# A change to a kernel

A Trainium2 kernel in raw Bass. Each change is traced through the code before it is run; then its result is given, and at the end why.

## The inputs

From the reference program:

~~~python
kernel_name = 'mk_decoder_postln_d2_seqx_r8_79bf08'
~~~

The reference program's inputs, by name, type and shape:

~~~text
x: float32 [16, 128, 256]
ctx_2048: float32 [16, 128, 256]
fside_S2_0: float32 [128]
L0_attn_w_attn: float32 [768, 256]
L0_attn_b_attn: float32 [768]
L0_attn_w_proj: float32 [256, 256]
L0_attn_b_proj: float32 [256]
L0_xattn_ssm_kernel: float32 [16, 256]
L0_xattn_D: float32 [16]
L0_ffn_W_g: float32 [1024, 256]
L0_ffn_W_u: float32 [1024, 256]
L0_ffn_W_d: float32 [256, 1024]
L1_attn_W_in: float32 [256, 1288]
L1_attn_conv_w: float32 [4, 768]
L1_attn_conv_b: float32 [768]
L1_attn_dt_bias: float32 [8]
L1_attn_A_log: float32 [8]
L1_attn_D: float32 [8]
L1_attn_norm_scale: float32 [512]
L1_attn_W_out: float32 [512, 256]
L1_xattn_k: float32 [16, 256]
L1_ffn_w_gate: float32 [1024, 256]
L1_ffn_w_up: float32 [1024, 256]
L1_ffn_w_down: float32 [256, 1024]
~~~

## The kernel

This version passes the check below. Parts that the changes do not touch are left out, as marked.

~~~python
from collections import namedtuple
from contextlib import ExitStack
import numpy as np
import concourse.bass as bass
from concourse import mybir
F32 = mybir.dt.float32
BF16 = mybir.dt.bfloat16
ALU = mybir.AluOpType
ACT = mybir.ActivationFunctionType
AX = mybir.AxisListType
P = 128
B, S, D = 16, 128, 256
# ... lines 13 to 15 left out
HM, J = 16, 8
# ... lines 17 to 19 left out
def upto(eng, sem, value):
    if not (isinstance(value, int) and value <= 0):
        eng.wait_ge(sem, value)
# ... lines 23 to 26 left out
def interleave(first, n_first, second, n_second, start):
    for i in range(max(n_first, start + n_second)):
        if i < n_first:
# ... lines 30 to 40 stand in the diff
        self.whole = ExitStack()
        self.scope = self.whole
        self.side = "left"
# ... lines 44 to 55 left out
def attention(ch, T, d, s):
# ... lines 57 to 66 left out
    mask = ch.sb("at_mask", [P, 2, S], BF16)
# ... lines 68 to 93 left out
    def sync(sp):
# ... lines 95 to 109 left out
        for dst, src in ((T["wgu0_low"], d["wgu0"][:, 0, :]), (T["wgu0_high"], d["wgu0"][:, 1, :].rearrange("p (a w) -> p a w", a=2)),
                         (T["wd0"][:, :, :], d["wd0"]), (T["toep"][:, :, :], d["toep0"]), (T["CTXT"][:, :, :], d["ctxT"]),
                         (T["mixD"][:, :], d["mixD"].partition_broadcast(P)), (T["tri"][:, :], d["tri"])):
            sp.dma_start(dst, src).then_inc(s["later_in"], 16)
        sp.wait_ge(s["later_in"], 112)
    def tensor(pe):
# ... lines 116 to 217 left out
        def x_turn(n):
# ... lines 219 to 250 left out
    def scalar(act):
        act.wait_ge(s["value_in"], 48)
        nc.scalar.copy(identb[:, :], ident[:, :])
        nc.scalar.copy(mask[:, :, :], maskf[:, :, :]).then_inc(s["consts"], 1)
        def keep_p(n, t):
# ... lines 256 to 284 left out
        def keep_x(n):
            if not 0 <= n < B:
                return
            act.wait_ge(s["x_made"], n + 1)
            nc.scalar.copy(XT[:, :, tok(n)], b1[:, 0:D].rearrange("p (c s) -> p c s", c=C)).then_inc(s["x_kept"], 1)
# ... lines 290 to 301 left out
    def vector(dve):
# ... lines 303 to 328 left out
        def sums(n):
            if not 0 <= n < B:
                return
            dve.wait_ge(s["back_made"], n + 1)
            nc.vector.reciprocal(RC[n % 2][:, :], b2[:, :].rearrange("p (h e) -> p h e", h=H0)[:, :, HD0]).then_inc(s["sum_inv"], 1)
# ... lines 334 to 340 left out
        def residual(n):
            if not 0 <= n < B:
                return
            dve.wait_ge(s["proj_made"], n + 1)
            dve.wait_ge(s["res_ready"], n + 1)
            nc.vector.tensor_tensor(Y[n % 3][:, :], b0[:, 0:D], XR[n % 2][:, :], ALU.add).then_inc(s["proj_kept"], 1)
        def stats(n):
            if not 0 <= n < B:
                return
            dve.wait_ge(s["proj_kept"], n + 1)
            nc.vector.bn_stats(ST[n % 2][:, :], Y[n % 3][:, :]).then_inc(s["stats1"], 1)
        def aggregate(n):
            if not 0 <= n < B:
                return
            held(dve, s["stats1"], n + 1, T["dve_passed"])
            nc.vector.bn_aggr(MV[n % 3][:, :], ST[n % 2][:, :]).then_inc(s["stats2"], 1)
        def norm_x(n):
            if not 0 <= n < B:
                return
            norm(dve, nc, Y[n % 3], X[:, n, :], MV[n % 3], RS[n % 2], s["rstd"], s["ln_done"], n)
# ... lines 361 to 380 left out
    def gpsimd(pool):
# ... lines 382 to 392 left out
        def residual(n):
# ... lines 394 to 400 left out
        def rstd(n):
            if not 0 <= n < B:
                return
            inv_std(pool, nc, T, MV[n % 3], VE[n % 2], RS[n % 2], T["eps5"], s["stats2"], s["eps_added"], s["rstd"], n)
        def step(i):
# ... lines 406 to 412 left out
            if i == 8:
                pool.wait_ge(s["later_in"], 112)
# ... lines 415 to 422 left out
def inv_std(pool, nc, T, mv, ve, rs, eps, stats, eps_added, rstd, b):
    pool.wait_ge(stats, b + 1)
    nc.gpsimd.tensor_tensor(ve[:, :], mv[:, 1:2], eps[:, :], ALU.add).then_inc(eps_added, 1)
    pool.wait_ge(eps_added, b + 1)
    nc.gpsimd.tensor_tensor(rs[:, :], ve[:, :], T["mhalf"][:, :], ALU.pow).then_inc(rstd, 1)
def norm(dve, nc, y, xn, mv, rs, rstd, ln_done, b):
    dve.wait_ge(rstd, b + 1)
    nc.vector.tensor_scalar(xn, y[:, :], mv[:, 0:1], rs[:, :], ALU.subtract, ALU.mult).then_inc(ln_done, 1)
HB, NI = B // 2, 2 * HM
def mixer(ch, T, d, s, before, name, toep, skip, banks):
# ... lines 433 to 439 left out
    def head(t):
        return t[:, :, :].rearrange("p c (b h j) -> p c h b j", b=B, h=HM)
    def sync(sp):
        if skip:
            sp.wait_ge(before["x_kept"], B)
            sp.wait_ge(before["diag_made"], HM)
# ... lines 446 to 448 left out
        else:
            sp.wait_ge(before["y1_made"], B)
# ... lines 451 to 477 left out
    def gpsimd(pool):
        def step(n):
            h, a = divmod(n, HM)
            if skip and n == 12:
                pool.wait_ge(before["x_kept"], B)
# ... lines 483 to 485 left out
            if not skip and a == 0:
                pool.wait_ge(before["x_kept"], HB * (h + 1))
# ... lines 488 to 494 left out
    def tensor(pe):
        def step(n):
            a = n % HM
            if skip and n == 0:
                pe.wait_ge(before["shifted"], 4 * B)
            if skip and n == 2:
                pe.wait_ge(before["back_kept"], B)
                pe.wait_ge(before["ct_kept"], B)
            if not skip and n == 0:
                pe.wait_ge(before["tapped"], CC * NG)
                pe.wait_ge(before["sz_made"], 4 * NG)
            if not skip and n == 1:
                pe.wait_ge(before["xs_kept"], B)
            if not skip and n == 2:
                pe.wait_ge(before["cbm_made"], B)
                pe.wait_ge(before["y1_made"], B)
# ... lines 511 to 516 left out
            if skip and n == 24:
# ... lines 518 to 521 left out
    def vector(dve):
        def times_q(n):
            h, a = divmod(n, HM)
            if skip and a == 0:
                dve.wait_ge(before["x_kept"], HB * (h + 1))
            dve.wait_ge(s["conved"], n + 1)
            upto(dve, s["reduced"], n - 1)
            for c in range(C):
                q = head(qt)[:, c, a, bass.ts(h, HB), :].unsqueeze(2).broadcast_to([P, HB, J, J])
                nc.vector.tensor_tensor(PR[n % 2][:, c, :, :].rearrange("p (b j) i -> p b j i", b=HB),
                                        bY[n % 3][c][:, :].rearrange("p (b j i) -> p b j i", b=HB, j=J), q, ALU.mult).then_inc(s["multed"], 1)
        def add_up(n):
            h, a = divmod(n, HM)
            dve.wait_ge(s["multed"], 2 * n + 2)
            if skip and n == HM:
                dve.wait_ge(s["signed"], 1)
            if not skip and n == 0:
                dve.wait_ge(before["y_made"], B)
                dve.wait_ge(before["args_made"], B)
            nc.vector.tensor_reduce(head(MIX)[:, :, a, bass.ts(h, HB), :], PR[n % 2][:, :, :, :].rearrange("p c (b j) i -> p c b j i", b=HB),
                                    op=ALU.add, axis=AX.X).then_inc(s["reduced"], 1)
        def step(n):
            times_q(n)
            if n:
                add_up(n - 1)
            if skip and n == 25:
                dve.wait_ge(s["totalled"], 1)
                nc.vector.tensor_scalar(T["wscale"][:, :], banks[0][:, 0:3], 1.0 / (FF * D), 1e-5, ALU.mult, ALU.max).then_inc(s["scales"], 1)
                dve.wait_ge(s["scales"], 1)
# ... lines 551 to 557 stand in the diff
        self.eng, self.sem, self.n = eng, sem, n
    def start(self, item):
        self.item, self.j = item, 0
# ... lines 561 to 565 left out
def ffn0(ch, T, d, s):
# ... lines 567 to 572 left out
    ST, MV, VE, RS = two("st", [P, 6]), two("mv", [P, 2]), two("ve", [P, 1]), two("rs", [P, 1])
# ... lines 574 to 580 left out
    def sync(sp):
# ... lines 582 to 585 left out
        for dst, src in later:
            sp.dma_start(dst, src).then_inc(s["later_in"], 16)
        sp.wait_ge(s["later_in"], 16 * len(later))
    def tensor(pe):
        def mix_turn(n):
            if not 0 <= n < B:
                return
            upto(pe, s["summed"], n)
            upto(pe, s["x_kept"], n - 9)
# ... lines 595 to 609 left out
        def gate(n, k):
# ... lines 611 to 613 left out
            upto(pe, s[f"silu{k}_made"], n)
# ... lines 615 to 623 left out
        def p_turn(n, k):
# ... lines 625 to 633 left out
        def down(n, k):
# ... lines 635 to 643 left out
        def x_turn(n):
# ... lines 645 to 647 left out
            pe.wait_ge(s["summed"], min(n + 10, B))
            upto(pe, s["x_kept"], n)
# ... lines 650 to 652 left out
        def step(i):
            mix_turn(i)
            gate(i - 3, 1)
            p_turn(i - 4, 0)
            p_turn(i - 4, 1)
            up(i - 3, 1)
            up(i - 3, 0)
            gate(i - 3, 0)
            x_turn(i - 9)
# ... lines 662 to 668 stand in the diff
                return
            act.wait_ge(s["q_turned"], n + 1)
            upto(act, s["u0_made"], n - 1)
            upto(act, s["g0_made"], n - 1)
            nc.scalar.copy(QT[n % 2][:, :, :], bQT[:, 0:D].rearrange("p (c s) -> p c s", c=C)).then_inc(s["q_kept"], 1)
        def silu(n, k):
            if not 0 <= n < B:
                return
            act.wait_ge(s[f"g{k}_made"], n + 1)
            act.wait_ge(s["inv_made"], n + 1)
            upto(act, s[f"p{k}_made"], n - 1)
            nc.scalar.activation(SL[n % 2][:, bass.ts(k, 512)], bG[k][:, :], ACT.Silu, scale=INV[n % 4][:, :]).then_inc(s[f"silu{k}_made"], 1)
        def keep_p(n, k):
# ... lines 682 to 686 left out
        def keep_x(n):
            if not 0 <= n < B:
                return
            act.wait_ge(s["x_turned"], n + 1)
            nc.scalar.copy(XT[:, :, tok(n)], b5[:, 0:D].rearrange("p (c s) -> p c s", c=C)).then_inc(s["x_kept"], 1)
        def step(i):
            keep_q(i)
            keep_p(i - 1, 0)
            keep_p(i - 1, 1)
# ... lines 696 to 702 stand in the diff
                return
            dve.wait_ge(s["mix_turned"], n + 1)
            nc.vector.tensor_tensor(Y[n % 2][:, :], b5[:, 0:D], X[:, n, :], ALU.add).then_inc(s["summed"], 1)
        def stats(n):
            if not 0 <= n < B:
                return
            dve.wait_ge(s["summed"], n + 1)
            nc.vector.bn_stats(ST[n % 2][:, :], Y[n % 2][:, :]).then_inc(s["stats1"], 1)
        def aggregate(n):
            if not 0 <= n < B:
                return
            upto(dve, s["va"], n - 1)
            held(dve, s["stats1"], n + 1, T["dve_passed"])
            nc.vector.bn_aggr(MV[n % 2][:, :], ST[n % 2][:, :]).then_inc(s["stats2"], 1)
        def norm_x(n):
            if not 0 <= n < B:
                return
            norm(dve, nc, Y[n % 2], X[:, n, :], MV[n % 2], RS[n % 2], s["rstd"], s["normed"], n)
# ... lines 721 to 744 left out
        def multiply(n, k):
            if not 0 <= n < B:
                return
            dve.wait_ge(s[f"silu{k}_made"], n + 1)
# ... lines 749 to 752 left out
        def add_down(n):
# ... lines 754 to 757 left out
        def stats3(n):
# ... lines 759 to 763 left out
            nc.vector.bn_aggr(MV3[n % 2][:, :], ST3[n % 2][:, :]).then_inc(s["stats3"], 1)
        def norm_out(n):
# ... lines 766 to 768 left out
        def step(i):
            add_x(i)
            quantise(i - 2)
            norm_out(i - 5)
            multiply(i - 3, 0)
            multiply(i - 3, 1)
            stats(i)
            norm_x(i - 1)
            peak(i - 1)
            add_down(i - 4)
            step_size(i - 1)
# ... lines 780 to 786 stand in the diff
                return
            inv_std(pool, nc, T, MV[n % 2], VE[n % 2], RS[n % 2], T["eps5"], s["stats2"], s["eps_added"], s["rstd"], n)
        def rstd3(n):
            if not 0 <= n < B:
                return
            inv_std(pool, nc, T, MV3[n % 2], VE3[n % 2], RS3[n % 2], T["eps5"], s["stats3"], s["eps_added3"], s["rstd3"], n)
        def rms(n):
# ... lines 794 to 796 left out
            pool.wait_ge(s["rstd"], n + 1)
# ... lines 798 to 811 left out
        def step(i):
            rstd(i)
            rms(i)
            rstd3(i - 3)
            step_back(i)
        return step
    return Stage(sync, tensor, scalar, vector, gpsimd)
NH, HP = 8, 64
DI = NH * HP
CC = (DI + 2 * P) // P
def late_tiles(ch, T):
    for n, shape in (("win", [P, C, DI + CC * P]), ("wout", [P, 4, D]), ("ns", [P, 4]), ("cw", [P, CC, 4]), ("cb", [P, CC]), ("dcol", [P, 4]),
# ... lines 824 to 838 left out
GB = 2
GS_ = GB * S
NG = B // GB
UNITS = [("x", r) for r in range(CC)] + [("z", r) for r in range(4)]
NU = len(UNITS)
def state_space(ch, T, d, s, before):
# ... lines 845 to 853 left out
    XC, SZ = two("xc", [P, CC, GS_]), two("sz", [P, 4, GS_])
# ... lines 855 to 857 left out
    Y, ST, MV, VE, RS = two("y", [P, D]), two("st", [P, 6]), two("mv", [P, 2]), two("ve", [P, 1]), two("rs", [P, 1])
    bT, bCB, bX0, bX1, bX2, bY, bXT, bO = T["banks"]
    bX = [bX0, bX1, bX2]
    row_in = [ch.sem(f"ss_row_in{k}") for k in range(2)]
    X, XT, DT, CUM, ident, tri, win, wout, cw, cb, dcol = (T[n] for n in ("X", "XT", "DT", "CUM", "ident", "tri", "win", "wout", "cw", "cb", "dcol"))
    ea = ch.sb("dt_ea", [P, NH])
    dtf = ch.sb("dt_f", [P, 512])
    du, de, dt_, dr, dz, dz2, dp, dm, da = (ch.sb(f"dt_{n}", [P, B, NH]) for n in "u e t r z z2 p m a".split())
    cumt = ch.sb("dt_cumt", [P, S])
    dt_made, dt_kept, dt_turned, dt_exped, math, pre, cum_made, cum_kept, cum_out, wout_made = (
        ch.sem(f"dt_{n}") for n in "made kept turned exped math pre cum_made cum_kept cum_out wout_made".split())
    def sync(sp):
        sp.wait_ge(cum_kept, 1)
        sp.dma_start(T["cum_rows"], cumt[:, :]).then_inc(cum_out, 16)
        sp.wait_ge(cum_out, 16)
        for a in range(B):
            upto(sp, s["args_made"], a - 1)
# ... lines 875 to 886 stand in the diff
            mm.then_inc(dt_turned, 1)
        def unit(g, n):
            if not 0 <= g < NG:
                return
            kind, r = UNITS[n]
            if n == 0:
                pe.wait_ge(before["x_kept"], GB * (g + 1))
            if g == 0 and n == 0:
                pe.wait_ge(before["later_in"], 160)
            if g == 0 and n < 3:
                pe.wait_ge(before[("silu1_made", "p1_made", "p0_made")[n]], B)
            back = NU * g + n - len(bX)
            if back >= 0:
                if UNITS[back % NU][0] == "x":
                    pe.wait_ge(s["tapped"], CC * (back // NU) + back % NU + 1)
                else:
                    pe.wait_ge(s["sz_made"], 4 * (back // NU) + back % NU - CC + 1)
            off = DI + P * r if kind == "x" else P * r
            for h in range(C):
                m = nc.tensor.matmul(bX[(NU * g + n) % 3][:, 0:GS_], win[:, h, off:off + P], XT[:, h, bass.ts(g, GS_)], start=(h == 0), stop=(h == C - 1))
            m.then_inc(s["unit_made"], 1)
        def x_back(n):
# ... lines 909 to 915 left out
        def c_times_b(n):
# ... lines 917 to 921 left out
            if n == 0:
                pe.wait_ge(cum_kept, 2)
            nc.tensor.matmul(bCB[:, 0:S], xc[:, 4, t], xc[:, 5, t], start=True, stop=True).then_inc(s["cb_made"], 1)
        def scan(n):
# ... lines 926 to 929 left out
            pe.wait_ge(s["m_made"], n + 1)
            for h in range(NH):
# ... lines 932 to 943 stand in the diff
                return
            pe.wait_ge(s["y2_made"], n + 1)
            upto(pe, s["out_free"], n)
            if n == 0:
                pe.wait_ge(wout_made, 4)
# ... lines 949 to 980 stand in the diff
            x_back(GB * (i - 1))
            unit(i, 4)
            square_sum(GB * (i - 2))
            unit(i, 5)
            x_back(GB * (i - 1) + 1)
            unit(i, 6)
            c_times_b(GB * (i - 1) + 1)
            unit(i, 7)
            out_product(GB * (i - 2))
            unit(i, 8)
# ... lines 991 to 1002 stand in the diff
            if not 0 <= g < NG:
                return
            act.wait_ge(s["unit_made"], NU * g + r + 1)
# ... lines 1006 to 1009 left out
            nc.scalar.activation(XC[g % 2][:, r, :], bX[(NU * g + r) % 3][:, 0:GS_], ACT.Identity, scale=cw[:, r, 3:4],
                                 bias=cb[:, r:r + 1]).then_inc(s["tap3_made"], 1)
        def gate(g, r):
            if not 0 <= g < NG:
                return
            act.wait_ge(s["unit_made"], NU * g + CC + r + 1)
            if r == 0:
                upto(act, s["y2_made"], GB * (g - 1))
            nc.scalar.activation(SZ[g % 2][:, r, :], bX[(NU * g + CC + r) % 3][:, 0:GS_], ACT.Silu).then_inc(s["sz_made"], 1)
        def silu(g):
            if not 0 <= g < NG:
                return
            act.wait_ge(s["tapped"], CC * g + CC)
            nc.scalar.activation(XC[g % 2][:, :, :], XC[g % 2][:, :, :], ACT.Silu).then_inc(s["xc_made"], 1)
        def keep_xs(n):
            if not 0 <= n < B:
                return
            act.wait_ge(s["xs_turned"], n + 1)
            upto(act, s["xdt_made"], n - 1)
            nc.scalar.copy(XS[n % 2][:, :], bXT[:, :]).then_inc(s["xs_kept"], 1)
        def floor(n):
            if not 0 <= n < B:
                return
            act.wait_ge(s["args_made"], n + 1)
            nc.scalar.activation(LA[n % 2][:, :, :], LA[n % 2][:, :, :], ACT.Relu).then_inc(s["floored"], 1)
        def decay(n):
            if not 0 <= n < B:
                return
            act.wait_ge(s["floored"], n + 1)
            nc.scalar.activation(LA[n % 2][:, :, :], LA[n % 2][:, :, :], ACT.Exp, scale=-1.0).then_inc(s["exped"], 1)
        def square(n):
            if not 0 <= n < B:
                return
            act.wait_ge(s["y2_made"], n + 1)
            upto(act, s["ss_made"], n - 1)
            nc.scalar.activation(SQ[n % 2][:, :, :], Y2[n % 2][:, :, :], ACT.Square).then_inc(s["sq_made"], 1)
        def keep_x(n):
            if not 0 <= n < B:
                return
# ... lines 1049 to 1076 stand in the diff
            square(GB * (i - 2) + 1)
            gate(i, 1)
# ... lines 1079 to 1106 stand in the diff
            chain(nc.vector.tensor_tensor(dz[:, :, :], de[:, :, :], dr[:, :, :], ALU.mult))
            chain(nc.vector.tensor_tensor(dz2[:, :, :], dz[:, :, :], dz[:, :, :], ALU.mult))
            chain(nc.vector.tensor_scalar(dp[:, :, :], dz2[:, :, :], 1.0 / 15, None, ALU.mult))
            for n in (13, 11, 9, 7, 5, 3):
                chain(nc.vector.scalar_tensor_tensor(dp[:, :, :], dp[:, :, :], 1.0 / n, dz2[:, :, :], ALU.add, ALU.mult))
            chain(nc.vector.scalar_tensor_tensor(dt_[:, :, :], dp[:, :, :], 1.0, dz[:, :, :], ALU.add, ALU.mult))
            chain(nc.vector.scalar_tensor_tensor(DT[:, :, :], dt_[:, :, :], 2.0, dm[:, :, :], ALU.mult, ALU.add))
            ec = ea[:, :].unsqueeze(1).broadcast_to([P, B, NH])
            chain(nc.vector.scalar_tensor_tensor(da[:, :, :], DT[:, :, :], -1.0, ec, ALU.mult, ALU.mult))
        def taps(g, r):
            if not 0 <= g < NG:
                return
            u = CC * g + r
            bank = bX[(NU * g + r) % 3][:, 0:GS_].rearrange("p (b s) -> p b s", b=GB)
# ... lines 1121 to 1129 left out
        def mask(n):
            if not 0 <= n < B:
                return
            dve.wait_ge(s["cb_made"], n + 1)
            nc.vector.tensor_tensor(CBM[n % 2][:, :], bCB[:, 0:S], tri[:, :], ALU.mult).then_inc(s["cbm_made"], 1)
        def matrix(n):
            if not 0 <= n < B:
                return
            dve.wait_ge(s["exped"], n + 1)
            dve.wait_ge(s["cbm_made"], n + 1)
            nc.vector.tensor_tensor(LA[n % 2][:, :, :], LA[n % 2][:, :, :], CBM[n % 2][:, :].unsqueeze(1).broadcast_to([P, NH, S]),
                                    ALU.mult).then_inc(s["m_made"], 1)
        def add_skip(n):
            if not 0 <= n < B:
                return
            dve.wait_ge(s["y_made"], n + 1)
            dve.wait_ge(s["xds_made"], n + 1)
            nc.vector.tensor_tensor(Y1[n % 2][:, :, :], bY[:, :].rearrange("p (r s) -> p r s", r=4), XDS[n % 2][:, :, :], ALU.add).then_inc(s["y1_made"], 1)
        def gated(n):
            if not 0 <= n < B:
                return
            dve.wait_ge(s["y1_made"], n + 1)
            dve.wait_ge(s["sz_made"], 4 * (n // GB) + 4)
            upto(dve, s["out_made"], n - 1)
            upto(dve, s["sq_made"], n - 1)
            nc.vector.tensor_tensor(Y2[n % 2][:, :, :], Y1[n % 2][:, :, :], SZ[(n // GB) % 2][:, :, tok(n % GB)], ALU.mult).then_inc(s["y2_made"], 1)
        def variance(n):
            if not 0 <= n < B:
                return
            dve.wait_ge(s["ss_made"], n + 1)
            upto(dve, s["ry_made"], n - 1)
            nc.vector.tensor_scalar(VY[n % 2][:, :], bT[:, D:D + 1], 1.0 / DI, 1e-5, ALU.mult, ALU.add).then_inc(s["vy_made"], 1)
        def residual(n):
            if not 0 <= n < B:
                return
            dve.wait_ge(s["out_made"], n + 1)
            dve.wait_ge(s["ry_made"], n + 1)
            upto(dve, s["normed"], n - 1)
            nc.vector.scalar_tensor_tensor(Y[n % 2][:, :], bO[:, 0:D], RY[n % 2][:, :], X[:, n, :], ALU.mult, ALU.add).then_inc(s["out_free"], 1)
        def stats(n):
            if not 0 <= n < B:
                return
            dve.wait_ge(s["out_free"], n + 1)
            nc.vector.bn_stats(ST[n % 2][:, :], Y[n % 2][:, :]).then_inc(s["stats1"], 1)
        def aggregate(n):
            if not 0 <= n < B:
                return
            held(dve, s["stats1"], n + 1, T["dve_passed"])
            nc.vector.bn_aggr(MV[n % 2][:, :], ST[n % 2][:, :]).then_inc(s["stats2"], 1)
        def norm_x(n):
            if not 0 <= n < B:
# ... lines 1181 to 1196 stand in the diff
            gated(GB * (i - 2) + 1)
            variance(GB * (i - 2))
            stats(GB * (i - 3) + 1)
            taps(i, 5)
            matrix(GB * (i - 1))
            mask(GB * (i - 1) + 1)
            aggregate(GB * (i - 3) + 1)
            norm_x(GB * (i - 3))
            matrix(GB * (i - 1) + 1)
            add_skip(GB * (i - 1))
            residual(GB * (i - 2))
            variance(GB * (i - 2) + 1)
            stats(GB * (i - 2))
            gated(GB * (i - 1))
            norm_x(GB * (i - 3) + 1)
# ... lines 1212 to 1223 stand in the diff
        for r_ in range(4):
            nc.gpsimd.tensor_scalar(T["wout"][:, r_, :], T["wout"][:, r_, :], T["ns"][:, r_:r_ + 1], None, ALU.mult).then_inc(wout_made, 1)
        def args(n):
# ... lines 1227 to 1230 left out
            if n == 0:
                pool.wait_ge(cum_kept, 2)
            upto(pool, s["y_made"], n - 1)
            nc.gpsimd.tensor_tensor(LA[k][:, :, :], CUM[:, bass.ts(n, NH)].unsqueeze(2).broadcast_to([P, NH, S]), ROW[k][:, :, :],
                                    ALU.subtract).then_inc(s["args_made"], 1)
        def root(n):
            if not 0 <= n < B:
                return
            pool.wait_ge(s["vy_made"], n + 1)
            upto(pool, s["out_free"], n - 1)
            nc.gpsimd.tensor_tensor(RY[n % 2][:, :], VY[n % 2][:, :], T["mhalf"][:, :], ALU.pow).then_inc(s["ry_made"], 1)
        def add_squares(n):
# ... lines 1243 to 1249 left out
        def skip(n):
# ... lines 1251 to 1253 left out
            if n == 0:
                pool.wait_ge(before["downed"], B)
# ... lines 1256 to 1258 left out
        def x_dt(n):
            if not 0 <= n < B:
                return
            held(pool, s["xs_kept"], n + 1, T["pool_passed"])
            upto(pool, s["y_made"], n - 1)
            nc.gpsimd.tensor_tensor(XDT[n % 2][:, :].rearrange("p (h e) -> p h e", h=NH), XS[n % 2][:, :].rearrange("p (h e) -> p h e", h=NH),
                                    DT[:, n, :].unsqueeze(2).broadcast_to([P, NH, HP]), ALU.mult).then_inc(s["xdt_made"], 1)
        def rstd(n):
            if not 0 <= n < B:
                return
            inv_std(pool, nc, T, MV[n % 2], VE[n % 2], RS[n % 2], T["eps5"], s["stats2"], s["eps_added"], s["rstd"], n)
        def step(i):
            args(GB * i)
            root(GB * (i - 2) + 1)
            args(GB * i + 1)
            add_squares(GB * (i - 1))
            skip(GB * i)
            x_dt(GB * i)
            rstd(GB * (i - 2))
            x_dt(GB * i + 1)
            root(GB * (i - 1))
# ... lines 1280 to 1286 stand in the diff
    def two(name, shape, dt=F32, n=2):
        return [ch.sb(f"f1_{name}{k}", shape, dt) for k in range(n)]
    bo, had, ws32 = (T[n] for n in ("bo", "had", "ws32"))
# ... lines 1290 to 1293 left out
    SL, H, H2 = two("silu", [P, FF]), two("h", [P, FF]), two("hmix", [P, FF])
# ... lines 1295 to 1297 left out
    ST, MV, VE, RS, NR = two("st", [P, 6]), two("mv", [P, 2]), two("ve", [P, 1]), two("rs", [P, 1]), two("nr", [P, 1])
# ... lines 1299 to 1304 left out
    names = ("consts mix_turned skip_made skip_free summed stats1 stats2 eps_added rstd offset normed peaks inv_made scaled shifted "
# ... lines 1306 to 1308 left out
             "stats31 stats3 eps_added3 rstd3 offset3 o_made skip_in").split()
# ... lines 1310 to 1320 left out
    def tensor(pe):
        def mix_turn(n):
            if not 0 <= n < B:
                return
            upto(pe, s["summed"], n)
# ... lines 1326 to 1328 left out
        def skip(n):
            if not 0 <= n < B:
                return
            pe.wait_ge(s["skip_in"], n + 1)
            nc.tensor.matmul(b5[:, D:2 * D], bo[:, :], E[n % 2][:, :], start=True, stop=True).then_inc(s["skip_made"], 1)
# ... lines 1334 to 1345 left out
        def gate(n, k):
# ... lines 1347 to 1392 left out
        def down(n):
# ... lines 1394 to 1396 left out
            pe.wait_ge(s["summed"], min(n + 8, B))
# ... lines 1398 to 1416 left out
    def scalar(act):
        act.wait_ge(s["consts"], 1)
        def norm_x(n):
            if not 0 <= n < B:
                return
            act.wait_ge(s["offset"], n + 1)
            nc.scalar.activation(X[:, n, :], Y[n % 2][:, :], ACT.Identity, scale=RS[n % 2][:, :], bias=NR[n % 2][:, :]).then_inc(s["normed"], 1)
# ... lines 1424 to 1429 left out
        def silu(n, k):
            if not 0 <= n < B:
                return
            act.wait_ge(s[f"g{k}_made"], n + 1)
            act.wait_ge(s["gs_made"], n + 1)
            upto(act, s[f"h{k}_made"], n - 1)
            nc.scalar.activation(SL[n % 2][:, bass.ts(k, 512)], bG[k][:, :], ACT.Silu, scale=GS[n % 4][:, :]).then_inc(s[f"silu{k}_made"], 1)
# ... lines 1437 to 1461 left out
        def norm_out(n):
# ... lines 1463 to 1481 left out
    def vector(dve):
# ... lines 1483 to 1494 left out
        def add_mix(n):
# ... lines 1496 to 1500 left out
            nc.vector.tensor_tensor(Y[n % 2][:, :], b5[:, 0:D], U2[n % 2][:, :], ALU.add).then_inc(s["summed"], 1)
        def stats(n):
            if not 0 <= n < B:
                return
            dve.wait_ge(s["summed"], n + 1)
            nc.vector.bn_stats(ST[n % 2][:, :], Y[n % 2][:, :]).then_inc(s["stats1"], 1)
        def aggregate(n):
            if not 0 <= n < B:
                return
            upto(dve, s["offset"], n - 1)
            held(dve, s["stats1"], n + 1, T["dve_passed"])
            nc.vector.bn_aggr(MV[n % 2][:, :], ST[n % 2][:, :]).then_inc(s["stats2"], 1)
# ... lines 1513 to 1539 left out
        def multiply(n, k):
            if not 0 <= n < B:
                return
            dve.wait_ge(s[f"silu{k}_made"], n + 1)
# ... lines 1544 to 1571 left out
        def add_down(n):
# ... lines 1573 to 1578 left out
        def stats3(n):
# ... lines 1580 to 1583 left out
        def aggregate3(n):
# ... lines 1585 to 1588 left out
            nc.vector.bn_aggr(MV3[n % 2][:, :], ST3[n % 2][:, :]).then_inc(s["stats3"], 1)
# ... lines 1590 to 1610 left out
    def gpsimd(pool):
# ... lines 1612 to 1615 left out
        def first(n):
# ... lines 1617 to 1652 left out
        def rstd(n):
            if not 0 <= n < B:
                return
            k = n % 2
            inv_std(pool, nc, T, MV[k], VE[k], RS[k], T["eps5"], s["stats2"], s["eps_added"], s["rstd"], n)
            pool.wait_ge(s["rstd"], n + 1)
            nc.gpsimd.tensor_scalar(NR[k][:, :], MV[k][:, 0:1], RS[k][:, :], -1.0, ALU.mult, ALU.mult).then_inc(s["offset"], 1)
# ... lines 1660 to 1681 left out
F0 = ("later_in mix_turned summed stats1 stats2 eps_added rstd normed peaks scaled shifted q_made q_turned q_kept "
      "g0_made g1_made u0_made u1_made silu0_made silu1_made p0_made p1_made p0_turned p1_turned p0_kept p1_kept "
      "downed down_free stats31 stats3 eps_added3 rstd3 normed3 x_turned x_kept va vb vc rstd2 inv_made").split()
SS = ("ones_set unit_made tap3_made tap tapped xc_made xs_turned xs_kept xds_made xdt_made cb_made cbm_made args_made floored exped m_made "
      "sz_made y_made y1_made y2_made sq_made sq_half sq_added ss_made vy_made ry_made out_made out_free stats1 stats2 "
      "eps_added rstd normed x_turned x_kept").split()
M1 = "kv_made conved multed reduced staged_in".split()
def program(nc, d, out):
    ch = Chip(nc)
    with ch.whole:
        T = {n: ch.sb(n, s, t) for n, s, t in (
# ... lines 1693 to 1696 left out
            ("wscale", [P, 3], F32), ("DT", [P, B, 8], F32), ("CUM", [P, S], F32), ("tri", [P, P], F32),
# ... lines 1698 to 1705 left out
        def tiles(f, *a, side="left", keep=None):
            ch.side = side
            with ExitStack() as own:
                ch.scope = own
                made = f(ch, T, *a)
                if keep is not None:
# ... lines 1712 to 1718 left out
        with ExitStack() as group:
            sa, sm = sems("at_", AT), sems("m0_", M0)
            m0 = tiles(mixer, d, sm, sa, "m0", T["toep"], True, G[4:8] + G[2:4], keep=group)
            at = tiles(attention, d, sa)
            tiles(staging_tiles)
            start, na = B + 2, B + 8
            with nc.Block() as block:
                @block.sync
                def _(sp):
                    at.sync(sp)
                    m0.sync(sp)
                @block.tensor
                def _(pe):
                    interleave(at.tensor(pe), na, m0.tensor(pe), NI, start)
                @block.scalar
                def _(act):
                    step = at.scalar(act)
                    for i in range(na):
                        step(i)
# ... lines 1738 to 1744 stand in the diff
        done()
        with ExitStack() as last:
            with ExitStack() as group:
                sf, ss, sm = sems("f0_", F0), sems("ss_", SS), sems("m1_", M1)
                tiles(late_tiles, keep=group)
                st = tiles(state_space, d, ss, sf, keep=group)
# ... lines 1751 to 1757 stand in the diff
                        f0.sync(sp)
                        st.sync(sp)
# ... lines 1760 to 1786 stand in the diff
                @block.sync
                def _(sp):
# ... lines 1789 to 1804 stand in the diff
    import concourse.bacc as _bacc
    from concourse import mybir as _mybir
    from concourse.bass_utils import run_bass_kernel_spmd as _run
# ... lines 1808 to 1827 left out
    lay = {
# ... lines 1829 to 1851 left out
        "tri": _np.triu(_np.ones((128, 128), _np.float32)),
# ... lines 1853 to 1873 left out
~~~

## The check

Each version is built for the chip and then run in the instruction-level simulator with its race detector on. The run must end, and the outputs must be finite and agree with the reference within bounds. A version can fail by a data race, a semaphore race, a deadlock, NaN or inf, wrong values, a read of memory that it has not written, or a refusal by the build. The simulator fills memory that was never written with NaN and refuses most reads of bytes that still belong to an earlier tile. The race detector takes semaphore waits and drains, with what follows from them, as order. Queue order serves between TensorE's matmuls and transposes, except in the row-tile case below; on another engine it does not order a compute instruction's write after an earlier compute instruction's read, whatever the distance. It also counts as data races, when nothing orders them, two engines on one PSUM bank and 32-partition quadrant, reads included; two matmuls from different row tiles of one tiling mode into one bank and quadrant; and two Pool instructions in which different Q7 cores both read or both write the same 16 partitions, the cores being counted from each operand's start partition. A wait on an engine's compute instruction covers its earlier compute instructions. Most reads of SBUF or PSUM bytes last written under another tensor's name are refused, padding included.

## Change 1, to the kernel above

~~~diff
--- before.py
+++ after.py
@@ -30,11 +30,9 @@
             first(i)
         if i >= start:
             second(i - start)
-def run(step, n):
-    for i in range(n):
+def run(step, first, stop):
+    for i in range(first, stop):
         step(i)
-def step_from(step, first):
-    return lambda i: step(first + i)
 class Chip:
     def __init__(self, nc):
         self.nc = nc
@@ -551,7 +549,7 @@
                 nc.vector.reciprocal(T["inv_w"][:, :], T["wscale"][:, :]).then_inc(s["scales"], 1)
             if n == NI - 1:
                 add_up(n)
-        return step
+        return step, times_q, add_up
     return Stage(sync, tensor, scalar, vector, gpsimd)
 class Chain:
     def __init__(self, eng, sem, n):
@@ -662,7 +660,7 @@
             down(i - 4, 0)
             q_turn(i - 2)
             down(i - 4, 1)
-        return step
+        return step, p_turn, down, x_turn
     def scalar(act):
         def keep_q(n):
             if not 0 <= n < B:
@@ -696,7 +694,7 @@
             silu(i, 1)
             silu(i, 0)
             keep_x(i - 6)
-        return step
+        return step, keep_p, keep_x
     def vector(dve):
         def add_x(n):
             if not 0 <= n < B:
@@ -780,7 +778,7 @@
             stats3(i - 4)
             aggregate(i)
             lift(i - 1)
-        return step
+        return step, add_down, stats3, norm_out
     def gpsimd(pool):
         def rstd(n):
             if not 0 <= n < B:
@@ -875,12 +873,13 @@
             sp.dma_start(ROW[a % 2][:, :, :].rearrange("p h s -> p (h s)"),
                          T["cum_rows"].rearrange("(b h) s -> b (h s)", b=B)[bass.ds(a, 1), :].broadcast_to([P, NH * S])).then_inc(row_in[a % 2], 16)
     def tensor(pe):
-        def front():
+        def dt_product():
             pe.wait_ge(before["x_kept"], B)
             for c in range(C):
                 for j in range(4):
                     mm = nc.tensor.matmul(bY[32 * j:32 * j + 32, :], T["wdt"][:, c, :], XT[:, c, bass.ts(j, 512)], start=(c == 0), stop=(c == C - 1))
             mm.then_inc(dt_made, 1)
+        def dt_turn():
             pe.wait_ge(dt_kept, 1)
             for c in range(4):
                 mm = nc.tensor.transpose(bO[:, bass.ts(c, P)], dtf[:, bass.ts(c, P)], ident[:, :])
@@ -932,12 +931,12 @@
                 o = HP * (h % 2)
                 m = nc.tensor.matmul(bY[o:o + HP, bass.ts(h // 2, S)], XDT[n % 2][:, bass.ts(h, HP)], LA[n % 2][:, h, :], start=True, stop=True)
             m.then_inc(s["y_made"], 1)
-        def square_sum(n):
+        def square_sum(n, turned=None):
             if not 0 <= n < B:
                 return
             pe.wait_ge(s["sq_added"], n + 1)
             upto(pe, s["vy_made"], n)
-            upto(pe, s["x_kept"], n - 4 - n % 2)
+            upto(pe, s["x_kept"], n - 4 - n % 2 if turned is None else turned)
             nc.tensor.matmul(bT[:, D:D + 1], SQ[n % 2][:, 0, :], ones[:, :], start=True, stop=True).then_inc(s["ss_made"], 1)
         def out_product(n):
             if not 0 <= n < B:
@@ -949,32 +948,28 @@
             for r in range(4):
                 m = nc.tensor.matmul(bO[:, 0:D], Y2[n % 2][:, r, :], wout[:, r, :], start=(r == 0), stop=(r == 3))
             m.then_inc(s["out_made"], 1)
-        def x_turn(n):
+        def x_turn(n, summed=None):
             if not 0 <= n < B:
                 return
             pe.wait_ge(s["normed"], n + 1)
             upto(pe, s["x_kept"], n)
-            pe.wait_ge(s["vy_made"], min(n + 6 - n % 2, B))
+            pe.wait_ge(s["vy_made"], n + 6 - n % 2 if summed is None else summed)
             for h in range(C):
                 m = nc.tensor.transpose(bT[:, bass.ts(h, S)], X[:, n, bass.ts(h, P)], ident[:, :])
             m.then_inc(s["x_turned"], 1)
+        def sums():
+            pe.wait_ge(s["ones_set"], 1)
+            pe.wait_ge(math, 15)
+            av = da[:, :, :].rearrange("p b h -> p (b h)")
+            nc.tensor.matmul(bCB[:, S:2 * S], av, tri[:, :], start=True, stop=True)
+            nc.tensor.matmul(bCB[:, 0:S], tri[:, :], av, start=True, stop=True).then_inc(cum_made, 1)
         def step(i):
-            if i == 1:
-                front()
             unit(i, 0)
             scan(GB * (i - 2) + 1)
-            if i > 1:
-                c_times_b(GB * (i - 1))
+            c_times_b(GB * (i - 1))
             unit(i, 1)
             x_turn(GB * (i - 5))
             unit(i, 2)
-            if i == 1:
-                pe.wait_ge(s["ones_set"], 1)
-                pe.wait_ge(math, 15)
-                av = da[:, :, :].rearrange("p b h -> p (b h)")
-                nc.tensor.matmul(bCB[:, S:2 * S], av, tri[:, :], start=True, stop=True)
-                nc.tensor.matmul(bCB[:, 0:S], tri[:, :], av, start=True, stop=True).then_inc(cum_made, 1)
-                c_times_b(0)
             out_product(GB * (i - 3) + 1)
             unit(i, 3)
             x_turn(GB * (i - 5) + 1)
@@ -991,12 +986,22 @@
             scan(GB * (i - 1))
             unit(i, 9)
             square_sum(GB * (i - 2) + 1)
-        def head(k):
-            unit(0, k)
-        return step, head
+        def begin(f0_p_turn, f0_down, f0_x_turn):
+            f0_p_turn(15, 0); f0_p_turn(15, 1); f0_x_turn(10); f0_x_turn(11); f0_down(15, 0); f0_down(15, 1); f0_x_turn(12); unit(0, 0); f0_x_turn(13)
+            unit(0, 1); f0_x_turn(14); unit(0, 2); f0_x_turn(15); unit(0, 3); dt_product(); unit(0, 4); unit(0, 5); dt_turn(); unit(0, 6); unit(0, 7)
+            unit(0, 8); unit(0, 9); unit(1, 0); x_back(0); unit(1, 1); sums(); unit(1, 2); unit(1, 3); c_times_b(0); x_back(1); unit(1, 4); unit(1, 5)
+            unit(1, 6); unit(1, 7); unit(1, 8); unit(1, 9); c_times_b(1); scan(0)
+        def end(mix):
+            scan(13); x_turn(6, 12); x_back(14); c_times_b(14); x_turn(7, 12); x_back(15); c_times_b(15); out_product(11); x_turn(8, 12); scan(14)
+            x_turn(9, 12); scan(15); out_product(12); mix(0); square_sum(12, 10); x_turn(10, 13); mix(1); x_turn(11, 13); mix(2); out_product(13)
+            square_sum(13, 12); mix(3); mix(4); out_product(14); square_sum(14, 12); mix(5); mix(6); out_product(15); square_sum(15, 12)
+            x_turn(12, 16); mix(7); x_turn(13, 16); mix(8); x_turn(14, 16); mix(9); x_turn(15, 16); mix(10); mix(11); mix(12); mix(13); mix(14)
+            mix(15); mix(16); mix(17)
+        return step, begin, end
     def scalar(act):
-        def front():
+        def a_exp():
             nc.scalar.activation(ea[:, :], T["a_log"][:, :], ACT.Exp)
+        def dt_exp():
             act.wait_ge(pre, 1)
             nc.scalar.activation(de[:, :, :], de[:, :, :], ACT.Exp).then_inc(dt_exped, 1)
         def tap3(g, r):
@@ -1049,28 +1054,19 @@
             act.wait_ge(s["x_turned"], n + 1)
             nc.scalar.copy(XT[:, :, tok(n)], bT[:, 0:D].rearrange("p (c s) -> p c s", c=C)).then_inc(s["x_kept"], 1)
         def step(i):
-            if i == 1:
-                front()
             tap3(i, 0)
-            if i > 1:
-                floor(GB * (i - 1))
+            floor(GB * (i - 1))
             tap3(i, 1)
             square(GB * (i - 2))
             keep_x(GB * (i - 5))
             tap3(i, 2)
-            if i > 1:
-                decay(GB * (i - 1))
+            decay(GB * (i - 1))
             tap3(i, 3)
             keep_x(GB * (i - 5) + 1)
             keep_xs(GB * (i - 1))
             tap3(i, 4)
-            if i > 1:
-                floor(GB * (i - 1) + 1)
+            floor(GB * (i - 1) + 1)
             tap3(i, 5)
-            if i == 1:
-                floor(0)
-                decay(0)
-                floor(1)
             keep_xs(GB * (i - 1) + 1)
             decay(GB * (i - 1) + 1)
             gate(i, 0)
@@ -1079,28 +1075,30 @@
             silu(i)
             gate(i, 2)
             gate(i, 3)
-        def head(k):
-            if k == 0:
-                act.wait_ge(before["later_in"], 160)
-            if k < CC:
-                tap3(0, k)
-            else:
-                gate(0, k - CC)
-                if k == CC + 1:
-                    silu(0)
-        return step, head
+        def begin(f0_keep_p, f0_keep_x):
+            act.wait_ge(before["later_in"], 160)
+            f0_keep_p(15, 0); f0_keep_p(15, 1); f0_keep_x(10); f0_keep_x(11); f0_keep_x(12); tap3(0, 0); f0_keep_x(13); tap3(0, 1); f0_keep_x(14)
+            tap3(0, 2); f0_keep_x(15); tap3(0, 3); tap3(0, 4); tap3(0, 5); gate(0, 0); a_exp(); dt_exp(); gate(0, 1); silu(0); gate(0, 2); tap3(1, 0)
+            gate(0, 3); keep_xs(0); tap3(1, 1); tap3(1, 2); tap3(1, 3); keep_xs(1); tap3(1, 4); tap3(1, 5); gate(1, 0); gate(1, 1); silu(1); floor(0)
+            gate(1, 2); decay(0); gate(1, 3); floor(1); decay(1)
+        def end():
+            square(12); keep_x(6); keep_xs(14); keep_x(7); floor(14); decay(14); floor(15); decay(15); keep_xs(15); keep_x(8); keep_x(9); square(13)
+            keep_x(10); keep_x(11); square(14); square(15); keep_x(12); keep_x(13); keep_x(14); keep_x(15)
+        return step, begin, end
     def vector(dve):
-        def front():
+        chain = Chain(dve, math, 0)
+        chain.start(0)
+        def dt_copy():
             dve.wait_ge(dt_made, 1)
             nc.vector.tensor_copy(dtf[:, :], bY[:, :]).then_inc(dt_kept, 1)
+        def dt_first():
             dve.wait_ge(dt_turned, 1)
-            chain = Chain(dve, math, 0)
-            chain.start(0)
             bc = T["dt_bias"][:, :].unsqueeze(1).unsqueeze(1).broadcast_to([P, 4, 4, NH])
             chain(nc.vector.tensor_tensor(du[:, :, :].rearrange("p (j c) h -> p j c h", j=4),
                                           bO[:, :].rearrange("p (c j w) -> p j c w", c=4, j=4)[:, :, :, 0:NH], bc, ALU.add))
             nc.vector.tensor_scalar(dm[:, :, :], du[:, :, :], 0.0, None, ALU.max)
             nc.vector.scalar_tensor_tensor(de[:, :, :], du[:, :, :], -1.0, du[:, :, :], ALU.mult, ALU.min).then_inc(pre, 1)
+        def dt_rest():
             dve.wait_ge(dt_exped, 1)
             chain(nc.vector.tensor_scalar(dt_[:, :, :], de[:, :, :], 2.0, None, ALU.add))
             chain(nc.vector.reciprocal(dr[:, :, :], dt_[:, :, :]))
@@ -1181,16 +1179,7 @@
                 return
             norm(dve, nc, Y[n % 2], X[:, n, :], MV[n % 2], RS[n % 2], s["rstd"], s["normed"], n)
         def step(i):
-            if i == 1:
-                front()
             taps(i, 0)
-            if i == 1:
-                dve.wait_ge(cum_made, 1)
-                nc.vector.tensor_copy(cumt[:, :], bCB[:, S:2 * S]).then_inc(cum_kept, 1)
-                nc.vector.tensor_copy(CUM[:, :], bCB[:, 0:S]).then_inc(cum_kept, 1)
-                mask(0)
-            taps(i, 1)
-            taps(i, 2)
             residual(GB * (i - 3) + 1)
             taps(i, 3)
             taps(i, 4)
@@ -1212,12 +1201,24 @@
             aggregate(GB * (i - 2))
             add_skip(GB * (i - 1) + 1)
             mask(GB * i)
-        def head(k):
-            if k == 0:
-                dve.wait_ge(before["later_in"], 160)
-            if k < CC:
-                taps(0, k)
-        return step, head
+        def keep_sums():
+            dve.wait_ge(cum_made, 1)
+            nc.vector.tensor_copy(cumt[:, :], bCB[:, S:2 * S]).then_inc(cum_kept, 1)
+            nc.vector.tensor_copy(CUM[:, :], bCB[:, 0:S]).then_inc(cum_kept, 1)
+        def begin(f0_add_down, f0_stats3, f0_norm_out):
+            dve.wait_ge(before["later_in"], 160)
+            f0_norm_out(14); f0_add_down(15); f0_stats3(15); taps(0, 0); f0_norm_out(15); taps(0, 1); taps(0, 2); taps(0, 3); dt_copy(); taps(0, 4)
+            dt_first(); taps(0, 5); dt_rest(); taps(1, 0); keep_sums(); taps(1, 1); taps(1, 2); taps(1, 3); taps(1, 4); taps(1, 5); mask(0); mask(1)
+            matrix(0); matrix(1); add_skip(0); mask(2); gated(0); add_skip(1)
+        def end(times_q, add_up):
+            mask(15); matrix(14); matrix(15); add_skip(14); norm_x(10); residual(11); stats(11); aggregate(11); add_skip(15); gated(13); times_q(0)
+            variance(12); norm_x(11); add_up(0); times_q(1); residual(12); stats(12); aggregate(12); add_up(1); times_q(2); norm_x(12); variance(13)
+            gated(14); add_up(2); residual(13); stats(13); aggregate(13); times_q(3); add_up(3); times_q(4); gated(15); variance(14); norm_x(13)
+            add_up(4); residual(14); stats(14); aggregate(14); times_q(5); add_up(5); norm_x(14); times_q(6); variance(15); add_up(6); residual(15)
+            stats(15); aggregate(15); times_q(7); add_up(7); norm_x(15); times_q(8); add_up(8); times_q(9); add_up(9); times_q(10); add_up(10)
+            times_q(11); add_up(11); times_q(12); add_up(12); times_q(13); add_up(13); times_q(14); add_up(14); times_q(15); add_up(15); times_q(16)
+            add_up(16); times_q(17)
+        return step, begin, end
     def gpsimd(pool):
         pool.wait_ge(before["later_in"], 160)
         nc.gpsimd.memset(ones[:, :], 1.0).then_inc(s["ones_set"], 1)
@@ -1280,7 +1281,11 @@
             add_squares(GB * (i - 1) + 1)
             skip(GB * i + 1)
             rstd(GB * (i - 2) + 1)
-        return step
+        def end(mix):
+            args(14); args(15); x_dt(14); skip(14); rstd(10); root(11); x_dt(15); mix(0); skip(15); add_squares(12); mix(1); rstd(11); mix(2)
+            root(12); add_squares(13); mix(3); rstd(12); mix(4); root(13); mix(5); add_squares(14); rstd(13); mix(6); root(14); add_squares(15)
+            mix(7); rstd(14); mix(8); mix(9); root(15); mix(10); rstd(15); mix(11); mix(12); mix(13); mix(14); mix(15); mix(16); mix(17)
+        return step, end
     return Stage(sync, tensor, scalar, vector, gpsimd)
 def ffn1(ch, T, d, out):
     nc = ch.nc
@@ -1738,7 +1743,7 @@
                     m0.scalar(act)
                 @block.vector
                 def _(dve):
-                    interleave(at.vector(dve), na, m0.vector(dve), NI, start)
+                    interleave(at.vector(dve), na, m0.vector(dve)[0], NI, start)
                 @block.gpsimd
                 def _(pool):
                     interleave(at.gpsimd(pool), na, m0.gpsimd(pool), NI, start)
@@ -1751,7 +1756,7 @@
                 f0 = tiles(ffn0, d, sf, side="right")
                 tiles(last_tiles, side="right", keep=last)
                 m1 = tiles(mixer, d, sm, ss, "m1", T["toep"], False, [G[2], G[3], G[4], G[6], G[1], G[5]], side="right", keep=group)
-                nf, n_head, n_space, heads_at, mix_at = B + 9, NU, NG + 5, B + 3, NG
+                nf, n_mixed = B + 3, 18
                 with nc.Block() as block:
                     @block.sync
                     def _(sp):
@@ -1760,27 +1765,36 @@
                         m1.sync(sp)
                     @block.tensor
                     def _(pe):
-                        step, head = st.tensor(pe)
-                        interleave(f0.tensor(pe), nf, head, n_head, heads_at)
-                        interleave(step_from(step, 1), n_space - 1, m1.tensor(pe), NI, mix_at - 1)
+                        (f0_step, *f0_last), (step, begin, end), mix = f0.tensor(pe), st.tensor(pe), m1.tensor(pe)
+                        run(f0_step, 0, nf)
+                        begin(*f0_last)
+                        run(step, 2, NG)
+                        end(mix)
+                        run(mix, n_mixed, NI)
                     @block.scalar
                     def _(act):
-                        step, head = st.scalar(act)
-                        interleave(f0.scalar(act), nf, head, n_head, heads_at)
-                        for i in range(1, n_space):
-                            step(i)
+                        (f0_step, *f0_last), (step, begin, end) = f0.scalar(act), st.scalar(act)
+                        run(f0_step, 0, B)
+                        begin(*f0_last)
+                        run(step, 2, NG)
+                        end()
                         m1.scalar(act)
                     @block.vector
                     def _(dve):
-                        step, head = st.vector(dve)
-                        interleave(f0.vector(dve), nf, head, n_head, heads_at)
-                        interleave(step_from(step, 1), n_space - 1, m1.vector(dve), NI, mix_at - 1)
+                        (f0_step, *f0_last), (step, begin, end), (mix, *parts) = f0.vector(dve), st.vector(dve), m1.vector(dve)
+                        run(f0_step, 0, nf)
+                        begin(*f0_last)
+                        run(step, 2, NG)
+                        end(*parts)
+                        run(mix, n_mixed, NI)
                     @block.gpsimd
                     def _(pool):
                         f0_step = f0.gpsimd(pool)
-                        for i in range(nf):
-                            f0_step(i)
-                        interleave(st.gpsimd(pool), n_space, m1.gpsimd(pool), NI, mix_at - 1)
+                        run(f0_step, 0, B + 4)
+                        (step, end), mix = st.gpsimd(pool), m1.gpsimd(pool)
+                        run(step, 0, NG - 1)
+                        end(mix)
+                        run(mix, n_mixed, NI)
             done()
             f1 = tiles(ffn1, d, out, keep=last)
             with nc.Block() as block:
@@ -1789,16 +1803,16 @@
                     f1.sync(sp)
                 @block.tensor
                 def _(pe):
-                    run(f1.tensor(pe), B + 9)
+                    run(f1.tensor(pe), 0, B + 9)
                 @block.scalar
                 def _(act):
-                    run(f1.scalar(act), B + 9)
+                    run(f1.scalar(act), 0, B + 9)
                 @block.vector
                 def _(dve):
-                    run(f1.vector(dve), B + 9)
+                    run(f1.vector(dve), 0, B + 9)
                 @block.gpsimd
                 def _(pool):
-                    run(f1.gpsimd(pool), B + 9)
+                    run(f1.gpsimd(pool), 0, B + 9)
             done()
 def kernel(**inputs):
     import numpy as _np
~~~

### Trace

1. The diff, hunk by hunk.
 - `run(step, first, stop)` replaces `run(step, n)`, and `step_from` goes.
 - The mixer's vector stage returns `step, times_q, add_up`.
 - `ffn0` tensor, scalar and vector return extra closures.
 - State-space tensor: `front` splits into `dt_product` and `dt_turn`, and `sums` is made from the `i == 1` block of `step` (banks bY, bO, bCB). `square_sum` and `x_turn` get a second argument, and the `min(..., B)` goes. `begin` and `end` are flat lists.
 - State-space scalar: `front` splits into `a_exp` and `dt_exp`. `floor`/`decay` lose `if i > 1`. `begin` and `end` are added.
 - State-space vector: `front` splits in three, `chain` moves out, and `keep_sums` is made. `step` loses the `i == 1` blocks together with `taps(i, 1)` and `taps(i, 2)`. `begin` and `end` are added.
 - Pool: `end(mix)`.
 - Program: attention takes `m0.vector(dve)[0]`; the shared block uses `run`/`begin`/`end`; `f1` uses `run(…, 0, B + 9)`.

2. Return shapes. `m0.vector(dve)[0]` matches the new triple. Unpacking `(f0_step, *f0_last)` gives three closures for tensor, two for scalar and three for vector, matching the `begin` signatures. In vector, `(mix, *parts)` gives `times_q, add_up`, as `end` expects. Pool's `f0.gpsimd` still returns a bare step. All arities agree.

3. The f0 tails. PE runs f0 steps 0..18, so `gate(15)`, `p_turn(14)`, `down(14)` and `x_turn(9)` are done; `begin` supplies `p_turn(15)`, `down(15)` and `x_turn(10..15)`. ACT runs 0..15, ending with `keep_p(14)`, `silu(15)` and `keep_x(9)`; `begin` supplies `keep_p(15)` and `keep_x(10..15)`. DVE runs 0..18, ending with `norm_out(13)`, `add_down(14)` and `stats3(14)`; `begin` gives `norm_out(14)`, `add_down(15)`, `stats3(15)` and `norm_out(15)`. Nothing is dropped or doubled here.

4. Does `begin` wait on itself? `x_turn(15)` follows `unit(0, 2)`; its input `norm_out(15)` follows `taps(0, 0)`, which needs only unit 0. `dt_product` waits on x_kept 16, from `keep_x(15)`, which follows `tap3(0, 2)`; unit(0,2) is already issued. `dt_turn` waits on `dt_kept`, after `taps(0, 3)`. `dt_exp` needs `pre`, set in `dt_first` after `taps(0, 4)`, before any later unit is needed. `unit(1, 0)` has back 7, a z unit, so it needs `sz_made` 2, which `gate(0, 1)` gives after `dt_exp`. `sums` needs math 15 from `dt_rest`, after `taps(0, 5)`. No cycle shows in these links.

5. The taps in `begin`. DVE issues `taps(0, 0..5)` and `taps(1, 0..5)`, twelve calls. PE waits `s["tapped"]` at `CC * (back // NU) + back % NU + 1`, which treats each call as one increment, and ACT's `silu(g)` waits `CC * g + CC`. After `begin` tapped is 12, and `silu(1)` needs exactly 12. `mask(2)` at the end of DVE's `begin` needs `c_times_b(2)` from PE step 2, which follows `scan(1)`; `matrix(1)` and `add_skip(0)` precede that mask, so it can be reached.

6. The main steps, `run(step, 2, NG)`, that is i = 2..7. Does the edited vector `step` still issue all six taps? The hunk keeps `taps(i, 0)`, removes `taps(i, 1)` and `taps(i, 2)`, then continues `residual(GB * (i - 3) + 1)`, `taps(i, 3)`, `taps(i, 4)`. The printed lines afterwards hold `taps(i, 5)`, and then the last hunk's context has `aggregate`, `add_skip`, `mask`. No added line puts `taps(i, 1)` or `taps(i, 2)` back; `begin` covers only groups 0 and 1, and `end` has no taps. So four calls remain per group.

7. Values for g = 2. Tapped starts at 12 and can reach at most 16 after `taps(2, 0)`, `taps(2, 3)`, `taps(2, 4)`, `taps(2, 5)`. PE:
 - `unit(2, 3)`: back 20, r = 0, needs 13.
 - `unit(2, 4)`: back 21, needs 14.
 - `unit(2, 5)`: back 22, needs 15.
 - `unit(2, 6)`: back 23, needs 16.
 - `unit(2, 7)`: back 24, r = 4, needs 17.
 
 The seventeenth increment would be `taps(3, 0)`. That reads bank bX for unit 30, made by `unit(3, 0)`, which PE issues only after `unit(2, 7)`. PE therefore waits for a unit behind itself. ACT is caught as well: `silu(2)` needs 18 and precedes `gate(2, 2)`.

8. Could the body of `taps` (lines left out) rescue this? Its increments serve groups 0 and 1 at exactly six per group, given the `silu` constant of the passing code. If its inner `tap` waits also count by `u = CC * g + r`, skipping r = 1 would stop `taps(2, 3)` sooner. That is still a wait never met.

9. Could a race come first? `unit(2, 4)` writes bank 24 % 3 = 0, last filled by unit 21, whose ACT reader is `tap3(2, 1)`. Its wait at 14 is met by `taps(2, 3)`, which works on what the later `tap3(2, 3)` made, so that ACT read is covered provided `taps` waits on `tap3_made`; the wait line itself is left out. There is no DVE reader of unit 21 any more. `unit(2, 5)` on bank 1 and `unit(2, 6)` on bank 2 follow increments from taps calls past the earlier readers. No collision shows before the stall.

10. Remaining places. `square_sum(12, 10)` and `x_turn(6, 12)` pass explicit thresholds. Removing `min` leaves `n + 6 - n % 2` for n up to 5 in steps 5..7, at most 10, so it is harmless. Mixer `times_q(0..17)` and `add_up(0..16)` continue into `run(mix, 18, 32)`, whose first step adds up 17. None of these is reached.

11. Weighing. The riskier-looking reordering in `begin` closes on its waits. The certain fault on every schedule is the loss of two tapped increments per group from group 2 on, leaving PE at `unit(2, 7)`, or DVE earlier, waiting for ever. The forecast is a deadlock.

Verdict before the run: it deadlocks (chance of passing: 2 in 100).

### Result

The version deadlocked.

~~~text
DeadlockException: Deadlock detected!
simulate(): machine quiescent with 33 timeline(s) still parked — deadlock:
  core 0 I-3506: parked on SemWait { wait: SyncWait { sync_type: semaphore, id: 154, ant_name: Some("ss_args_made"), wait_mode: sem_ge_imm, wait_value: Some(5), wait_reg: None }, receive_overhead_ns: 0 }
  core 0 I-4519: parked on SemWait { wait: SyncWait { sync_type: semaphore, id: 146, ant_name: Some("ss_tapped"), wait_mode: sem_ge_imm, wait_value: Some(14), wait_reg: None }, receive_overhead_ns: 29 }
  core 0 I-5747: parked on SemWait { wait: SyncWait { sync_type: semaphore, id: 143, ant_name: Some("ss_unit_made"), wait_mode: sem_ge_imm, wait_value: Some(25), wait_reg: None }, receive_overhead_ns: 8 }
[cut]
~~~

## Trying a fix

Step 6 found it: the vector `step` lost `taps(i, 1)` and `taps(i, 2)`. `ss_tapped` at 14 is `unit(2, 4)`, and `ss_unit_made` at 25 is `tap3(2, 4)` behind it. The early stop fits step 8; `ss_args_made` at 5 is a consequence. The message is cut.

~~~diff
--- before.py
+++ after.py
@@ -1181,4 +1181,6 @@
         def step(i):
             taps(i, 0)
+            taps(i, 1)
+            taps(i, 2)
             residual(GB * (i - 3) + 1)
             taps(i, 3)
~~~

Six taps per group return in the order of the passing version, so `tapped` reaches 48 after group 7, which `silu` and the mixer need. Counting calls over `begin`, steps 2 to 7 and `end` (on Pool, steps 0 to 6 and `end`) finds every index of each state-space closure once. The risk is a fault the deadlock hid: the new flat `end` lists, with their explicit thresholds, run for the first time, and some waits lie in left-out lines. Chance of passing: 87 in 100.

The patched version failed with a data race.

~~~text
RaceCondition: Single-core race (core 0)
READ(ss_ysum1) without proper synchronization with prior op WRITE(ss_ysum1) which is DVE instruction #867, but this READ is only synchronized with DVE instructions through #865.
Prior Instruction I-7353 : DVE TensorTensor wait:S[ss_xds_made]>=16 out=[dt.float32@ss_ysum1_set:[[512, 128], [1, 512]]] in=[dt.float32@bank5_set:[[512, 128], [1, 512]], dt.float32@wd0_set+1536:[[2048, 128], [1, 512]]] op=AluOpType.add  update:S[ss_y1_made]++1
Current Instruction I-7358 : DVE TensorTensor wait:S[ss_sq_made]>=12 out=[dt.float32@ss_y21_set:[[512, 128], [1, 512]]] in=[dt.float32@ss_ysum1_set:[[512, 128], [1, 512]], dt.float32@ss_sz0_set+128:[[1024, 128], [256, 4], [1, 128]]] op=AluOpType.mult  update:S[ss_y2_made]++1
~~~

### A second try, on top of the first

The run shows the deadlock gone and a second fault behind it. `ss_ysum1` is `Y1[1]`. Vector instruction 867, I-7353, is `add_skip(15)`: it waits for `ss_xds_made` at 16. The reader I-7358, with `ss_sq_made` at 12, is `gated(13)`. Change 1's `end` issues `add_skip(15)` first, so `Y1[15 % 2]` replaces the sum of item 13 before it is used, while the wait of `gated(13)` at `y1_made` 14 does not cover that write. A longer wait would only multiply item 15. The read has to precede the write and be ordered before it. Putting `gated(13)` before `matrix(15)` does both: `scan(15)` waits for `m_made` 16, and `add_skip(15)` for `y_made` 16. Items 12, 14 and 15 are already placed properly.

~~~diff
--- before.py
+++ after.py
@@ -1214,5 +1214,5 @@
             matrix(0); matrix(1); add_skip(0); mask(2); gated(0); add_skip(1)
         def end(times_q, add_up):
-            mask(15); matrix(14); matrix(15); add_skip(14); norm_x(10); residual(11); stats(11); aggregate(11); add_skip(15); gated(13); times_q(0)
+            mask(15); matrix(14); gated(13); matrix(15); add_skip(14); norm_x(10); residual(11); stats(11); aggregate(11); add_skip(15); times_q(0)
             variance(12); norm_x(11); add_up(0); times_q(1); residual(12); stats(12); aggregate(12); add_up(1); times_q(2); norm_x(12); variance(13)
             gated(14); add_up(2); residual(13); stats(13); aggregate(13); times_q(3); add_up(3); times_q(4); gated(15); variance(14); norm_x(13)
~~~

`gated(13)` now needs `out_made` 12 earlier. That is `out_product(11)`, which the tensor `end` issues before `scan(14)` and `scan(15)` and which needs only residuals and gates of the main steps, so no cycle shows. The other two-deep tiles in `end` were recounted and each rewrite follows its last reader. The risk left is a wait in a left-out line, such as the mixer's, that the flat order meets differently. Chance of passing: 84 in 100.

The patched version passed the check.

The pass confirms that both faults are gone and that `end` runs to its end. The patch cures the second: `gated(13)` reads item 13's sum before `add_skip(15)` replaces it. It gives up only the place that change 1 gave that gate: `matrix(15)` now queues behind it. No run tested this hunk without the restored taps, and the patched version was not run on a chip. Try 1's early stop and its `ss_args_made` reading rest on left-out lines.

## Why change 1 failed

The deciding rule comes from the code: a `wait_ge` whose remaining increments lie behind itself is never met. In the passing kernel `head` issued the six taps of group 0, and `step` all six for each later group.

The second fault has its own rule, from the code as well: in a tile used by `n % 2`, the write for item n + 2 may come only after the last read of item n, and ordered after it. The reader's own wait for at least a count does not by itself hold back a later write, which leaves the count high enough; the write has to be ordered after the read, as the patch does it. The old `step(i)` kept the rule by issuing `gated(GB * (i - 2) + 1)` ahead of `matrix(GB * (i - 1) + 1)` and `add_skip(GB * (i - 1) + 1)`; the flat `end` lost that order for item 13.

A chip would hang on the first fault too (not run), because the waits are the program's own. The second would there give item 13 the wrong sum whenever `add_skip(15)` lands first, as the queue places it.

The trace in hindsight. Step 6 decided the deadlock: the two calls are removed and nothing puts them back.

Step 7 places the stop at 17, "PE therefore waits for a unit behind itself" at `unit(2, 7)`; the run stops PE at `unit(2, 4)`. ACT too stops before step 7's `silu(2)`. Step 9's "wait at 14 is met by `taps(2, 3)`" is false: 14 was never reached, so the `unit(2, 5)` and `unit(2, 6)` of that step were never issued. Step 11's "PE at `unit(2, 7)`" repeats the error, though its "or DVE earlier" allows the real place.

Step 8 guessed at left-out lines inside `taps`; the early stop supports that guess without printing the wait. The links of step 4 held in every run.

Step 10 looked at `end` for thresholds and for the mixer's indices, not for the order of writes and reads in two-deep tiles, and set it aside with "None of these is reached". Once the taps were back it was reached, and the second fault lay there.

To carry over. When a loop step is split into flat head and tail lists, count for every trip of the remaining loop the calls that increment each semaphore against the waits computed per group, here six `taps` per group against `CC * g` thresholds. Then check in the flat lists that each tile chosen by `n % 2` is read for item n before it is written for item n + 2, and that a wait, a chain of waits or a drain orders the write after the read.
